# Evacuating the transposed query and key stacks from PSUM straight into their row buffers, with one on-chip DMA per side for the repeated rows

A Trainium2 kernel in raw Bass, reviewed for correctness before it was run.

## The reference

~~~python
import numpy as np
import jax
import jax.numpy as jnp
def _softmax(x, axis=-1):
    return jax.nn.softmax(x, axis=axis)
def _gelu(x):
    return jax.nn.gelu(x, approximate=True)
def _silu(x):
    return jax.nn.silu(x)
def _sigmoid(x):
    return jax.nn.sigmoid(x)
def _layernorm(x, axis=-1, eps=1e-05):
    m = jnp.mean(x, axis=axis, keepdims=True)
    v = jnp.var(x, axis=axis, keepdims=True)
    return (x - m) / jnp.sqrt(v + eps)
def _scatter_add(tgt, idx, src, axis=0):
    return tgt.at[idx].add(src)
def _segment_sum(src, seg, n):
    return jax.ops.segment_sum(src, seg, n)
kernel_name = 'mk_flamingo_gated_d1_seqx_r4_f8da83'
def setup_inputs(seed: int=0):
    np.random.seed(seed)
    _w = jnp.asarray
    def _rec_inputs():
        import jax
        import jax.numpy as jnp
        _rk = jax.random.key(seed)
        x = 7.22e-05 + 1 * jax.random.normal(jax.random.fold_in(_rk, 1), (64, 128, 256), jnp.float32)
        _lenS = 128 - jax.random.randint(jax.random.fold_in(_rk, 7), (64,), 0, max(1, 128 // 4) + 1, jnp.int32)
        _lenS2 = 128 - jax.random.randint(jax.random.fold_in(_rk, 8), (64,), 0, max(1, 128 // 4) + 1, jnp.int32)
        _ctx_1024P = jax.random.normal(jax.random.fold_in(_rk, 11), (64, 16, 256), jnp.float32)
        _ctx_1024c = jax.random.dirichlet(jax.random.fold_in(_rk, 511), 0.3 * jnp.ones((16,), jnp.float32), (64, 128))
        _ctx_1024t = jnp.einsum('bsk,bkd->bsd', _ctx_1024c, _ctx_1024P)
        _ctx_1024t = _ctx_1024t * jax.lax.rsqrt(jnp.mean(jnp.square(_ctx_1024t)) + 1e-12) * 0.953939
        ctx_1024 = 4.13588e-05 + 0.999923 * (_ctx_1024t + 0.3 * jax.random.normal(jax.random.fold_in(_rk, 611), (64, 128, 256), jnp.float32))
        _g = jax.random.normal(jax.random.fold_in(_rk, 9001), (2, 1), jnp.float32)
        _g = jnp.sign(_g) * jnp.maximum(jnp.abs(_g), 1.0) + (_g == 0) * 1.0
        g_xattn = _g[0]
        g_ffn = _g[1]
        return (x, ctx_1024, g_xattn, g_ffn)
    x, ctx_1024, g_xattn, g_ffn = _rec_inputs()
    def _L0_xattn_setup():
        import jax, jax.numpy as jnp
        import numpy as np
        NUM_HEADS = 16
        key = jax.random.key(seed)
        kq, kk, kv = jax.random.split(key, 3)
        B, S, E = (4, 512, 256)
        Q = jax.random.normal(kq, (B, S, E), dtype=jnp.float32)
        K = jax.random.normal(kk, (B, S, E), dtype=jnp.float32)
        V = jax.random.normal(kv, (B, S, E), dtype=jnp.float32)
        return {'Q': Q, 'K': K, 'V': V}
    _L0_xattn_all = _L0_xattn_setup()
    _L0_xattn_in = {k: v for k, v in _L0_xattn_all.items() if k in ()}
    del _L0_xattn_all
    def _L0_ffn_setup():
        import jax, jax.numpy as jnp
        import numpy as np
        N_BLOCKS = 16
        BLOCK = 64
        TOP_K = N_BLOCKS // 4
        key = jax.random.key(seed)
        ks = jax.random.split(key, 7)
        D, H = (256, 1024)
        s = lambda k, shape, scale: jax.random.normal(k, shape, dtype=jnp.float32) * scale
        return {'x': s(ks[0], (4, 1024, D), 1.0), 'w_router': s(ks[1], (D, N_BLOCKS), 0.03), 'b_router': s(ks[2], (N_BLOCKS,), 0.01), 'w1': s(ks[3], (H, D), 0.03), 'b1': s(ks[4], (H,), 0.01), 'w2': s(ks[5], (D, H), 0.03), 'b2': s(ks[6], (D,), 0.01)}
    _L0_ffn_all = _L0_ffn_setup()
    _L0_ffn_in = {k: v for k, v in _L0_ffn_all.items() if k in ('w_router', 'b_router', 'w1', 'b1', 'w2', 'b2')}
    del _L0_ffn_all
    return {'x': x, 'ctx_1024': ctx_1024, 'g_xattn': g_xattn, 'g_ffn': g_ffn, 'L0_ffn_w_router': _L0_ffn_in['w_router'], 'L0_ffn_b_router': _L0_ffn_in['b_router'], 'L0_ffn_w1': _L0_ffn_in['w1'], 'L0_ffn_b1': _L0_ffn_in['b1'], 'L0_ffn_w2': _L0_ffn_in['w2'], 'L0_ffn_b2': _L0_ffn_in['b2']}
def reference(x, ctx_1024, g_xattn, g_ffn, L0_ffn_w_router, L0_ffn_b_router, L0_ffn_w1, L0_ffn_b1, L0_ffn_w2, L0_ffn_b2):
    import jax
    import jax.numpy as jnp
    def _L0_xattn_ref(Q, K, V):
        import jax, jax.numpy as jnp
        import numpy as np
        NUM_HEADS = 16
        B, S, E = Q.shape
        H = NUM_HEADS
        d_k = E // H
        q = Q.reshape(B, S, H, d_k).transpose(0, 2, 1, 3)
        k = K.reshape(B, S, H, d_k).transpose(0, 2, 1, 3)
        v = V.reshape(B, S, H, d_k).transpose(0, 2, 1, 3)
        scale = 1.0 / np.sqrt(d_k).astype(np.float32)
        scores = jnp.einsum('bhqd,bhkd->bhqk', q, k) * scale
        causal_mask = jnp.tril(jnp.ones((S, S), dtype=bool))
        scores = jnp.where(causal_mask, scores, jnp.finfo(scores.dtype).min)
        attn = jax.nn.softmax(scores, axis=-1)
        out = jnp.einsum('bhqk,bhkd->bhqd', attn, v)
        return out.transpose(0, 2, 1, 3).reshape(B, S, E)
    def _L0_ffn_ref(x, w_router, b_router, w1, b1, w2, b2):
        import jax, jax.numpy as jnp
        import numpy as np
        N_BLOCKS = 16
        BLOCK = 64
        TOP_K = N_BLOCKS // 4
        orig_shape = x.shape
        D = orig_shape[-1]
        xf = x.reshape(-1, D)
        prob = jax.nn.softmax(xf @ w_router + b_router, axis=-1)
        _, idx = jax.lax.top_k(prob, TOP_K)
        mask = (idx[:, :, None] == jnp.arange(N_BLOCKS)[None, None, :]).any(axis=1)
        mask = mask.astype(x.dtype)
        w1b = w1.reshape(N_BLOCKS, BLOCK, D)
        b1b = b1.reshape(N_BLOCKS, BLOCK)
        w2b = jnp.transpose(w2.reshape(D, N_BLOCKS, BLOCK), (1, 2, 0))
        h = jax.nn.relu(jnp.einsum('nd,ebd->neb', xf, w1b) + b1b[None])
        y = jnp.einsum('neb,ebd,ne->nd', h, w2b, mask)
        y = y + b2[None, :]
        return y.reshape(orig_shape)
    x = x + jnp.tanh(g_xattn[0]) * _L0_xattn_ref(_layernorm(x, axis=-1), ctx_1024, ctx_1024)
    x = x + jnp.tanh(g_ffn[0]) * _L0_ffn_ref(_layernorm(x, axis=-1), L0_ffn_w_router, L0_ffn_b_router, L0_ffn_w1, L0_ffn_b1, L0_ffn_w2, L0_ffn_b2)
    return x
_drawn_inputs = setup_inputs
def setup_inputs(seed=0):
    import zlib
    import numpy as np
    out = dict(_drawn_inputs(seed))
    spreads = {}
    factors = {'L0_ffn_b_router': 3.368, 'L0_ffn_b1': 22.703, 'L0_ffn_b2': 7.084}
    for name, (base, spread) in spreads.items():
        noise = np.random.default_rng([zlib.crc32(name.encode()), seed]).standard_normal(out[name].shape)
        drawn = base * np.exp(spread * noise) if base else spread * noise
        out[name] = jnp.asarray(drawn.astype(out[name].dtype))
    for name, factor in factors.items():
        out[name] = (out[name] * factor).astype(out[name].dtype)
    return out
~~~

## The kernel before

This version passed the check below.

Parts that the change does not touch are left out, as marked.

~~~python
from contextlib import ExitStack
import numpy as np
import concourse.bass as bass
from concourse import mybir
ALU = mybir.AluOpType
ACT = mybir.ActivationFunctionType
F32 = mybir.dt.float32
F32R = mybir.dt.float32r
BF16 = mybir.dt.bfloat16
AX_X = mybir.AxisListType.X
P = 128
HEADS = 16
SLOTS = 6
PARTS = 3
BANKS, BANK = 8, 512
GROUP = 4
PAIR = 2
PAD = 32
BLOCKS, TOP_K = 16, 4
LN_EPS = 1e-5
NEG = -(2.0 ** 126)
EXP_LOW = -87.33
TAKEN = -1.0e30
FILLER = 1.0e30
MADE = 4
Q_SLOTS = {"high": slice(0, 4, 3), "mid": slice(1, 2), "low": slice(2, 3)}
K_SLOTS = {"high": slice(0, 3, 2), "mid": slice(1, 2), "low": slice(3, 4)}
Q_REPEATED, K_REPEATED = 0, 1
LOAD_AHEAD = 5
FFN_LAG = 6
class Queue:
    def __init__(self):
        self.number = {}
        self.begin(None, None)
    def begin(self, engine, semaphore):
        self.engine, self.semaphore, self.count, self.waited = engine, semaphore, 0, {}
    def run(self, emit, *product):
        if product:
            self.count += 1
            self.number[product] = self.count
        if self.engine is not None:
            instruction = emit(self.engine)
            if product:
                instruction.then_inc(self.semaphore, 1)
    def wait(self, maker, *product):
        if self.engine is not None:
            self.wait_semaphore(maker.semaphore_of(), maker.number[product])
    def wait_semaphore(self, semaphore, value):
        if self.engine is not None and self.waited.get(semaphore.name, 0) < value:
            self.engine.wait_ge(semaphore, value)
            self.waited[semaphore.name] = value
    def settle(self):
        if self.count:
            self.wait_semaphore(self.done, self.count)
    def semaphore_of(self):
        return self.done
def build(nc, A_x, A_ctx, A_g_xattn, A_g_ffn, A_w_router, A_b_router, A_w1T, A_b1, A_w2T, A_b2, out):
    N, S, D = A_x.shape
    HID = A_w1T.shape[1]
    HD = D // HEADS
    BLOCK = HID // BLOCKS
    KC = D // P
    HC = HID // P
    STACK = SLOTS * HD
    MAX_ROW = STACK + 1
    HALF = S // 2
    GROUPS = N // GROUP
    HB = BANK // S
    HEAD_OF = [2 * n for n in range(HEADS // 2)] + [2 * n + 1 for n in range(HEADS // 2)]
    MADE_ROWS = MADE * HD
    PAIRS_S = HEADS // 2 * S
    VW = HD + 1
    SCALE = float(HD) ** -0.5
    assert S == P and N % GROUP == 0 and HEADS // HB == 4 and MAX_ROW + PARTS <= P and HC == 8 and 2 * MADE_ROWS == P
    ctx = ExitStack()
    with ctx:
        def sb(name, shape, dt):
            return ctx.enter_context(nc.sbuf_tensor(name, shape, dt))
        def sem(name):
            return ctx.enter_context(nc.semaphore(name))
        banks = [ctx.enter_context(nc.psum_tensor(f"bank{i}", [P, BANK], F32)) for i in range(BANKS)]
        ident = sb("ident", [P, P], F32)
        ident16 = sb("ident16", [P, P], BF16)
        causal = sb("causal", [P, HB, S], BF16)
        half_power = sb("half_power", [P, 1], F32)
        gates = sb("gates", [P, 2], F32)
# ... lines 87 to 98 left out
        XS, CS, GS, VS = 8, 4, 8, 4
        x_in = sb("x_in", [P, XS, D], F32)
        c_in = sb("c_in", [P, CS, D], F32)
        stats1 = sb("stats1", [P, 2, 6], F32)
        mv1 = sb("mv1", [P, 2, 2], F32)
        ve1 = sb("ve1", [P, 2, 1], F32)
        rstd1 = sb("rstd1", [P, 2, 1], F32)
        qn = sb("qn", [P, 2, D], F32)
        q_rest = sb("q_rest", [P, 2, D], F32)
        k_rest = sb("k_rest", [P, 2, D], F32)
        q_stack = sb("q_stack", [P, 2, HEADS, MADE, HD], BF16)
        k_stack = sb("k_stack", [P, 2, HEADS, MADE, HD], BF16)
        q_made = sb("q_made", [P, 2, PAIRS_S], BF16)
        k_made = sb("k_made", [P, 2, PAIRS_S], BF16)
        v_ones = sb("v_ones", [P, VS, HEADS * VW + PAD - VW], F32)
        qT = sb("qT", [P, 2, HEADS * S], BF16)
        kT = sb("kT", [P, 2, HEADS * S], BF16)
        neg_max = sb("neg_max", [P, 2, HEADS], F32)
        max_rest = sb("max_rest", [P, 2, 2, HEADS], F32)
        max_parts = sb("max_parts", [P, 2, PARTS, HEADS], BF16)
        maxT = sb("maxT", [PARTS * HEADS, 2, S], BF16)
        weights = sb("weights", [P, 2, HEADS, S], F32)
        oT = sb("oT", [P, 2, BANK], F32)
        gain = sb("gain", [P, 2, 2, HEADS], F32)
        att = sb("att", [P, D], F32)
        x2 = sb("x2", [P, 2, D], F32)
# ... lines 125 to 135 left out
        top8 = sb("top8", [P, GROUP, 8], F32)
        shifted = sb("shifted", [P, GROUP, BLOCKS], F32)
        below = sb("below", [P, GROUP, BLOCKS + 4], F32)
        chosen = sb("chosen", [P, GROUP, 8], F32)
# ... lines 140 to 146 left out
        b1_row = y_out[0:1].rearrange("p a b d -> p (a b d)")
        pe, act, dve, pool = (Queue() for _ in range(4))
        for queue, name in ((pe, "pe_done"), (act, "act_done"), (dve, "dve_done"), (pool, "pool_done")):
            queue.done = sem(name)
        sync = Queue()
        sync.done = sem("sync_done")
        x_landed = [sem(f"x_landed{i}") for i in range(XS // PAIR)]
        c_landed = [sem(f"c_landed{i}") for i in range(CS // PAIR)]
        gates_landed = sem("gates_landed")
        small_landed = sem("small_landed")
        w_landed = sem("w_landed")
        b1_landed = sem("b1_landed")
        q_landed = [sem(f"q_landed{i}") for i in range(2)]
        k_landed = [sem(f"k_landed{i}") for i in range(2)]
        max_landed = [sem(f"max_landed{i}") for i in range(2)]
        y_stored = [sem(f"y_stored{i}") for i in range(2)]
        def landed(semaphores, b):
            turn, n = divmod(b // PAIR, len(semaphores))
            return semaphores[n], 16 * (turn + 1)
        STACK_DMAS = 4
        def stack_landed(semaphores, b):
            return semaphores[b % 2], 16 * STACK_DMAS * (b // 2 + 1)
        def heads_view(ap):
            return ap.rearrange("p (h d) -> p h d", d=HD)
        def weight_pieces(i):
            n, turn = divmod(i, 3)
            if n not in (0, 1) or turn == 2:
                return []
            high, low = ((w1_high, w1_low), (w2_high, w2_low))[n]
            high, low = (t[:].rearrange("p c n -> p (c n)") for t in (high, low))
            size = KC * HID // 4
            cols = [slice((2 * turn + m) * size, (2 * turn + m + 1) * size) for m in range(2)]
            return [(f"w{n + 1}", 2 * turn + m, w_stage[:, c], high[:, c], low[:, c]) for m, c in enumerate(cols)]
        def ffn_phase(i):
            g, phase = divmod(i - FFN_LAG, GROUP)
            return (g, phase) if 0 <= g < GROUPS else (None, None)
        def router_group(i):
            b = i - 2
            return b // GROUP if 0 <= b < N and b % GROUP == GROUP - 1 else None
        FIRST, LAST = -3, GROUP * (GROUPS - 1) + FFN_LAG + 3
        ITERATIONS = range(FIRST, LAST + 1)
        bank_of = {}
        def tensor_program(q):
            ring = []
            def take(name, *freed_by):
                n = len(ring)
                bank_of[name] = n % BANKS
                if n >= BANKS:
                    q.wait(*ring[n - BANKS])
                ring.append(freed_by)
                return banks[n % BANKS]
            def mm(*product, **args):
                q.run(lambda e: e.matmul(**args), *product)
            def tr(out_, in_, identity, *product):
                q.run(lambda e: e.transpose(out_, in_, identity), *product)
            def stacks_transposed(b):
                s = b % 2
                for side, stack, maker, name in (("q", q_stack, dve, "q low"), ("k", k_stack, pool, "k low")):
                    q.wait(maker, name, b)
                    bank = take((side + "T", b), dve if side == "q" else act, side + "T", b)[:].bitcast(BF16)
                    for h in range(0, HEADS, 2):
                        last = (side + "T", b) if h == HEADS - 2 else ()
                        tr(bank[:, h // 2 * S:(h // 2 + 1) * S],
                           stack[:, s, h:h + 2].rearrange("p h s d -> p (h s d)"), ident16[:], *last)
            def scores(b):
                s = b % 2
                q.wait_semaphore(*stack_landed(q_landed, b))
                q.wait_semaphore(*stack_landed(k_landed, b))
                for u in range(HEADS // HB):
                    bank = take(("score", b, u), dve, "max", b, u)
                    for j in range(HB):
                        h = u * HB + j
                        cols = slice(h * S, (h + 1) * S)
                        mm(out=bank[:, j * S:(j + 1) * S], lhsT=qT[0:MAX_ROW, s, cols],
                           rhs=kT[0:MAX_ROW, s, cols], start=j == 0, stop=False)
                    per_head = bank[:].rearrange("p (h k) -> p h k", k=S)
                    for half in range(2):
                        own = slice(half * HALF, (half + 1) * HALF)
                        last = ("score", b, u) if half else ()
                        mm(*last, out=per_head[own, :, own], lhsT=ident16[:, own], rhs=causal[:, :, own],
                           start=False, stop=True, tile_position=(0, half * HALF))
            def max_transposed(b):
                s = b % 2
                q.wait(dve, "max low", b)
                bank = take(("maxT", b), dve, "maxT", b)[:].bitcast(BF16)
                tr(bank[0:PARTS * HEADS, 0:S], max_parts[:, s].rearrange("p a h -> p (a h)"),
                   ident16[:], "maxT", b)
            def shifted_scores(b):
                s = b % 2
                q.wait_semaphore(max_landed[s], 16 * (b // 2 + 1))
                for u in range(HEADS // HB):
                    bank = take(("shifted", b, u), act, "exp", b, u)
                    for j in range(HB):
                        h = u * HB + j
                        cols = slice(h * S, (h + 1) * S)
                        last = ("shifted", b, u) if j == HB - 1 else ()
                        mm(*last, out=bank[:, j * S:(j + 1) * S], lhsT=kT[0:MAX_ROW + PARTS, s, cols],
                           rhs=qT[0:MAX_ROW + PARTS, s, cols], start=True, stop=True)
# ... lines 245 to 257 left out
            def out_transposed(b):
                s = b % 2
                bank = take(("o", b), dve, "att", b)
                q.wait(act, "oT", b)
                for g in range(HEADS // HB):
                    last = ("o", b) if g == HEADS // HB - 1 else ()
# ... lines 264 to 271 left out
            def router_logits(g):
                bank = take(("logitT", g), act, "logitT", g)
                q.wait(act, "xT", g * GROUP + GROUP - 1)
                for c in range(KC):
                    for t in range(GROUP):
# ... lines 277 to 280 left out
            def logits_back(g):
                bank = take(("logit", g), dve, "logit", g)
                q.wait(act, "logitT", g)
                tr(bank[:, 0:P], logitT[:], ident[:], "logit", g)
            def unused_transposed(g):
# ... lines 286 to 288 left out
            def hidden(g, c):
# ... lines 290 to 300 left out
                if c == 0:
                    q.wait(dve, "unusedT", g)
                    q.wait(pool, "select", GROUP - 1, 2)
                    q.wait_semaphore(b1_landed, 16 * (1 + GROUP))
# ... lines 305 to 332 left out
            for i in ITERATIONS:
# ... lines 334 to 344 left out
                if g is not None:
                    if g == 0:
                        q.wait_semaphore(small_landed, 16 * (KC + 2))
# ... lines 348 to 356 left out
                if i + 1 == 0:
                    q.wait(pool, "causal mask")
                    q.wait(pool, "kT rows")
                    q.wait(dve, "qT rows")
                work = [(shifted_scores, i), (scores, i + 1)]
                for stage, b in work[::-1] if i < FFN_LAG - 1 else work:
                    if 0 <= b < N:
                        stage(b)
        def scalar_program(q):
            def cast(stack, slots, source, s):
                n = len(range(*slots.indices(SLOTS)))
                q_in = heads_view(source).unsqueeze(2).to_broadcast([P, HEADS, n, HD])
                return lambda e: e.copy(stack[:, s, :, slots, :], q_in)
            def q_cast(b, part):
                s = b % 2
                if part == "high":
                    q.wait(dve, "qn", b)
                    if b >= 2:
                        q.wait(pe, "qT", b - 2)
                    q.run(cast(q_stack, Q_SLOTS["high"], qn[:, s], s), "q high", b)
                else:
                    q.wait(dve, "q rest", b)
                    q.run(cast(q_stack, Q_SLOTS["mid"], q_rest[:, s], s), "q mid", b)
            def k_cast(b, part):
                s = b % 2
                if part == "high":
                    q.wait_semaphore(*landed(c_landed, b))
                    if b >= 2:
                        q.wait(pe, "kT", b - 2)
                    q.run(cast(k_stack, K_SLOTS["high"], c_in[:, b % CS], s), "k high", b)
                else:
                    q.wait(pool, "k rest", b)
                    q.run(cast(k_stack, K_SLOTS["mid"], k_rest[:, s], s), "k mid", b)
            def k_evacuated(b):
                q.wait(pe, "kT", b)
                if b >= 2:
                    q.wait_semaphore(*stack_landed(k_landed, b - 2))
                bank = banks[bank_of[("kT", b)]][:].bitcast(BF16)
                q.run(lambda e: e.copy(k_made[:, b % 2, :], bank), "kT", b)
            def exponentials(b):
                s = b % 2
                if b >= 2:
                    q.wait(pe, "oT", b - 2)
                for u in range(HEADS // HB):
                    q.wait(pe, "shifted", b, u)
                    bank = banks[bank_of[("shifted", b, u)]]
                    q.run(lambda e: e.activation(
                        weights[:, s, u * HB:(u + 1) * HB, :].rearrange("p h q -> p (h q)"), bank[:],
                        ACT.Exp, scale=SCALE), "exp", b, u)
            def relu_high(g, c):
                q.wait(pe, "hidden", g, c)
                if g >= 1:
                    q.wait(pe, "ffn", g - 1, GROUP - 1)
                bank = banks[bank_of[("hidden", g, c)]]
                q.run(lambda e: e.activation(h_high[:, c, :], bank[:], ACT.Relu), "h high", g, c)
            def ffn_piece(i, n):
                g, phase = ffn_phase(i)
                if g is not None and phase < 2:
                    relu_high(g, phase * 4 + n)
            def weights_high(i):
                for name, m, stage, high, _ in weight_pieces(i):
                    q.wait_semaphore(w_landed, 16 if name == "w1" else 32)
                    q.run(lambda e: e.copy(high, stage), name + " high", m)
                if i == 2:
                    q.wait_semaphore(b1_landed, 16)
                    q.run(lambda e: e.copy(b1_parts[:, 0], b1_row), "b1 high")
                if i == 5:
                    q.wait(pool, "b1 rest")
                    q.run(lambda e: e.copy(b1_parts[:, 1], b1_row), "b1 mid")
            for i in ITERATIONS:
                if 0 <= i - 1 < N:
                    exponentials(i - 1)
                if 0 <= i + 1 < N:
                    k_evacuated(i + 1)
                if 0 <= i + 2 < N:
                    k_cast(i + 2, "high")
                ffn_piece(i, 0)
                if 0 <= i - 2 < N:
                    b = i - 2
                    g, t = divmod(b, GROUP)
                    q.wait(pe, "xT", b)
                    if b >= GROUP:
                        q.wait(dve, "xT low", b - 1)
                        q.wait(pe, "logitT", g - 1)
                    bank = banks[bank_of[("xT", b)]]
                    q.run(lambda e: e.copy(xT[:, :, t, :], bank[:, 0:D].rearrange("p (c s) -> p c s", s=S)),
                          "xT", b)
                if 0 <= i + 2 < N:
# ... lines 445 to 447 left out
                if 0 <= i - 1 < N:
                    b = i - 1
                    q.wait(pe, "oT", b)
                    bank = banks[bank_of[("oT", b)]]
                    q.run(lambda e: e.copy(oT[:, b % 2, :], bank[:]), "oT", b)
                g = router_group(i)
                if g is not None:
                    q.wait(pe, "logitT", g)
                    bank = banks[bank_of[("logitT", g)]]
                    q.run(lambda e: e.copy(logitT[:], bank[:, 0:S]), "logitT", g)
                if 0 <= i + 2 < N:
                    q_cast(i + 2, "mid")
# ... lines 460 to 462 left out
                if i == 0:
                    q.wait_semaphore(gates_landed, 32)
                    q.run(lambda e: e.activation(tanh_g[:], gates[:], ACT.Tanh), "tanh")
        def vector_program(q):
# ... lines 467 to 481 left out
            def layernorm_stats(b):
                q.wait_semaphore(*landed(x_landed, b))
# ... lines 484 to 489 left out
            def q_remainder(b):
                s = b % 2
                q.wait(act, "q high", b)
                q.run(lambda e: e.tensor_tensor(heads_view(q_rest[:, s]), heads_view(qn[:, s]),
                                                q_stack[:, s, :, 0, :], ALU.subtract), "q rest", b)
            def q_lowest(b):
                s = b % 2
                q.wait(act, "q mid", b)
                q.run(lambda e: e.tensor_tensor(q_stack[:, s, :, 2, :], heads_view(q_rest[:, s]),
                                                q_stack[:, s, :, 1, :], ALU.subtract), "q low", b)
            def row_maximum(b):
                s = b % 2
                for u in range(HEADS // HB):
                    q.wait(pe, "score", b, u)
                    bank = banks[bank_of[("score", b, u)]]
                    q.run(lambda e: e.tensor_reduce(
                        out=neg_max[:, s, u * HB:(u + 1) * HB], in_=bank[:].rearrange("p (h k) -> p h k", h=HB),
                        axis=AX_X, op=ALU.max, negate=True), "max", b, u)
            def maximum_parts(b):
                s = b % 2
                parts, rest = max_parts[:, s], max_rest[:, s]
                q.wait(q, "max", b, HEADS // HB - 1)
                if b >= 2:
                    q.wait(pe, "maxT", b - 2)
                q.run(lambda e: e.tensor_copy(parts[:, 0], neg_max[:, s]), "max high", b)
                q.wait(q, "max high", b)
                q.run(lambda e: e.tensor_tensor(rest[:, 0], neg_max[:, s], parts[:, 0], ALU.subtract), "max rest", b)
                q.wait(q, "max rest", b)
                q.run(lambda e: e.tensor_copy(parts[:, 1], rest[:, 0]), "max mid", b)
                q.wait(q, "max mid", b)
                q.run(lambda e: e.tensor_tensor(parts[:, 2], rest[:, 0], parts[:, 1], ALU.subtract), "max low", b)
            def maximum_rows(b):
                s = b % 2
                q.wait(pe, "maxT", b)
                if b >= 2:
                    q.wait_semaphore(max_landed[s], 16 * (b // 2))
                bank = banks[bank_of[("maxT", b)]][0:PARTS * HEADS, :].bitcast(BF16)
                q.run(lambda e: e.tensor_copy(maxT[:, s, :], bank[:, 0:S]), "maxT", b)
            def q_evacuated(b):
                q.wait(pe, "qT", b)
                if b >= 2:
                    q.wait_semaphore(*stack_landed(q_landed, b - 2))
                bank = banks[bank_of[("qT", b)]][:].bitcast(BF16)
                q.run(lambda e: e.tensor_copy(q_made[:, b % 2, :], bank), "qT", b)
            def attention_added(b):
                s = b % 2
                q.wait(pe, "o", b)
                bank = banks[bank_of[("o", b)]][:].rearrange("p (h d) -> p h d", d=PAD)
                q.run(lambda e: e.reciprocal(gain[:, s, 0].unsqueeze(2), bank[:, :, HD:HD + 1]), "1/sum", b)
                q.wait(q, "1/sum", b)
                if b == 0:
                    q.wait(act, "tanh")
                q.run(lambda e: e.tensor_scalar(gain[:, s, 1], gain[:, s, 0], tanh_g[:, 0:1], None, ALU.mult),
                      "gain", b)
                q.wait(q, "gain", b)
                in_heads = att[:].rearrange("p (h o d) -> p o h d", o=2, d=HD)
                q.run(lambda e: e.tensor_tensor(
                    in_heads, bank[:, :, 0:HD].rearrange("p (o h) d -> p o h d", o=2),
                    gain[:, s, 1].rearrange("p (o h) -> p o h", o=2).unsqueeze(3)
                    .to_broadcast([P, 2, HEADS // 2, HD]), ALU.mult), "att", b)
                q.wait(q, "att", b)
                if b >= 2:
# ... lines 552 to 555 left out
            def normalised_again(b):
                s = b % 2
                q.wait(pool, "rstd2", b)
                if b >= 2:
                    q.wait(pe, "xT", b - 2)
                q.run(lambda e: e.tensor_scalar(xn[:, s], x2[:, s], mv2[:, s, 0:1], rstd2[:, s],
                                                ALU.subtract, ALU.mult), "xn", b)
            def x_parts(b):
                g, t = divmod(b, GROUP)
                gs = g % 2
                q.wait(act, "xT", b)
                if g >= 2 and t == 0:
                    q.wait(pe, "hidden", g - 2, HC - 1)
                q.run(lambda e: e.tensor_copy(xT_high[:, gs, :, t, :], xT[:, :, t, :]), "xT high", b)
                q.wait(q, "xT high", b)
                q.run(lambda e: e.tensor_tensor(xT_low[:, gs, :, t, :], xT[:, :, t, :],
                                                xT_high[:, gs, :, t, :].bitcast(F32), ALU.subtract), "xT low", b)
            def relu_low(g, c):
                q.wait(act, "h high", g, c)
                bank = banks[bank_of[("hidden", g, c)]]
                q.run(lambda e: e.scalar_tensor_tensor(h_low[:, c, :], bank[:], 0.0, h_high[:, c, :].bitcast(F32),
                                                       ALU.max, ALU.subtract), "h low", g, c)
            def finished(g, t):
                b = g * GROUP + t
                pair = b // 2
                q.wait(pe, "ffn", g, t)
                if b % 2 == 0 and pair >= 2:
                    q.wait_semaphore(y_stored[pair % 2], 16 * (pair // 2))
                if b == 0:
                    q.wait(act, "tanh")
                q.wait(pool, "x2 b2", b)
                bank = banks[bank_of[("ffn", g, t)]]
# ... lines 588 to 597 left out
            def route(g):
                q.wait(pe, "logit", g)
                bank = banks[bank_of[("logit", g)]][:, 0:P].rearrange("p (t e) -> p t e", e=PAD)
                if g == 0:
                    q.wait_semaphore(small_landed, 16 * (KC + 2))
# ... lines 603 to 609 left out
                largest = top8[:, :, 0:1]
                q.run(lambda e: e.tensor_tensor(shifted[:], logit[:], largest.to_broadcast([P, GROUP, BLOCKS]),
                                                ALU.subtract), "shifted", g)
                q.run(lambda e: e.tensor_tensor(top_rest[:], top8[:, :, 0:TOP_K],
                                                largest.to_broadcast([P, GROUP, TOP_K]), ALU.subtract), "top rest", g)
                q.wait(q, "shifted", g)
                q.run(lambda e: e.tensor_scalar(below[:, :, 0:BLOCKS], shifted[:], EXP_LOW, None, ALU.max), "below", g)
                q.wait(q, "top rest", g)
                q.run(lambda e: e.tensor_scalar(chosen[:, :, 0:TOP_K], top_rest[:], EXP_LOW, None, ALU.max),
# ... lines 619 to 621 left out
                    q.run(lambda e: e.match_replace(out=marked[:, t, :], in_to_replace=chosen[:, t, :],
                                                    in_values=below[:, t, :], imm_value=TAKEN), "marked", g, t)
                q.wait(q, "marked", g, GROUP - 1)
                q.run(lambda e: e.tensor_scalar(unused[:, :, 0:BLOCKS], marked[:, :, 0:BLOCKS], TAKEN, -1.0,
                                                ALU.is_equal, ALU.add), "unused", g)
            q.run(lambda e: e.memset(half_power[:], -0.5), "half_power")
            constants()
            for i in ITERATIONS:
                if 0 <= i < N:
                    row_maximum(i)
                    maximum_parts(i)
                if 0 <= i + 1 < N:
                    q_evacuated(i + 1)
                if 0 <= i + 3 < N:
                    layernorm_stats(i + 3)
                if 0 <= i + 2 < N:
                    normalised(i + 2)
                if 0 <= i - 2 < N:
                    x_parts(i - 2)
                ffn_piece(i, 0)
                if 0 <= i + 2 < N:
                    q_remainder(i + 2)
                ffn_piece(i, 1)
                if 0 <= i < N:
                    maximum_rows(i)
# ... lines 647 to 657 left out
                if g is not None:
                    q.wait(pe, "unusedT", g)
                    bank = banks[bank_of[("unusedT", g)]][:].bitcast(BF16)
                    q.run(lambda e: e.tensor_copy(unusedT[:, g % 2, :], bank[:, 0:S]), "unusedT", g)
                if i == 1:
                    q.wait_semaphore(small_landed, 16 * (KC + 2))
                    q.wait(act, "tanh")
                    q.run(lambda e: e.tensor_scalar(gated_b2[:], b2_all[:], tanh_g[:, 1:2], None, ALU.mult), "gated b2")
        def pool_program(q):
# ... lines 667 to 671 left out
            def k_remainder(b):
                s = b % 2
                q.wait(act, "k high", b)
                q.run(lambda e: e.tensor_tensor(heads_view(k_rest[:, s]), heads_view(c_in[:, b % CS, :]),
                                                k_stack[:, s, :, 0, :], ALU.subtract), "k rest", b)
            def k_lowest(b):
                s = b % 2
                q.wait(act, "k mid", b)
                q.run(lambda e: e.tensor_tensor(k_stack[:, s, :, 3, :], heads_view(k_rest[:, s]),
                                                k_stack[:, s, :, 1, :], ALU.subtract), "k low", b)
            def values(b):
                q.wait_semaphore(*landed(c_landed, b))
                if b >= VS:
                    q.wait(pe, "oT", b - VS)
                v = v_ones[:, b % VS, 0:HEADS * VW].rearrange("p (h w) -> p h w", w=VW)
                q.run(lambda e: e.tensor_copy(v[:, :, 0:HD], heads_view(c_in[:, b % CS, :])), "v", b)
            def causal_weights(b):
                s = b % 2
                for half in range(2):
                    w = weights[:, s, half * 2 * HB:(half + 1) * 2 * HB, :]
                    q.wait(act, "exp", b, half * 2 + 1)
                    q.run(lambda e: e.affine_select(out=w, in_=w, compare_op=ALU.is_ge, fill=0.0, base=0,
                                                    pattern=[[0, 2 * HB], [1, S]], channel_multiplier=-1),
# ... lines 695 to 716 left out
            def weights_low(i):
                for name, m, stage, high, low in weight_pieces(i):
                    q.wait(act, name + " high", m)
                    q.run(lambda e: e.tensor_tensor(low, stage, high.bitcast(F32), ALU.subtract), name + " low", m)
                if i == 4:
                    q.wait(act, "b1 high")
                    q.run(lambda e: e.tensor_tensor(b1_row, b1_row, b1_parts[:, 0], ALU.subtract), "b1 rest")
                if i == 5:
                    q.wait(act, "b1 mid")
                    q.run(lambda e: e.tensor_tensor(b1_parts[:, 2], b1_row, b1_parts[:, 1], ALU.subtract),
                          "b1 parts")
# ... lines 728 to 769 left out
        def sync_program(q):
            def dma(semaphore, dst, src):
                q.run(lambda e: e.dma_start(dst, src).then_inc(semaphore, 16))
            def load(n):
                tiles = slice(n * PAIR, (n + 1) * PAIR)
                xs, cs = n % (XS // PAIR), n % (CS // PAIR)
                if n * PAIR >= CS:
                    b = n * PAIR - CS + PAIR - 1
                    q.wait(pool, "k rest", b)
                    q.wait(pool, "v", b)
                dma(c_landed[cs], c_in[:, cs * PAIR:(cs + 1) * PAIR, :], A_ctx[tiles].rearrange("b p d -> p b d"))
                if n * PAIR >= XS:
                    q.wait(dve, "x2", n * PAIR - XS + PAIR - 1)
                dma(x_landed[xs], x_in[:, xs * PAIR:(xs + 1) * PAIR, :], A_x[tiles].rearrange("b p d -> p b d"))
            def stacks(b):
                s = b % 2
                if b >= 2:
                    q.wait(pe, "shifted", b - 2, HEADS // HB - 1)
                for maker, name, made, rows, semaphore, repeated in (
                        (dve, "qT", q_made, qT, q_landed[s], Q_REPEATED),
                        (act, "kT", k_made, kT, k_landed[s], K_REPEATED)):
                    q.wait(maker, name, b)
                    for odd in range(2):
                        first, cols = odd * MADE_ROWS, slice(odd * PAIRS_S, (odd + 1) * PAIRS_S)
                        dma(semaphore, rows[0:MADE_ROWS, s, cols], made[first:first + MADE_ROWS, s, :])
                        first += repeated * HD
                        dma(semaphore, rows[MADE_ROWS:STACK, s, cols],
                            made[first:first + STACK - MADE_ROWS, s, :])
            load(0)
            dma(gates_landed, gates[:, 0:1], A_g_xattn.partition_broadcast(P))
            dma(gates_landed, gates[:, 1:2], A_g_ffn.partition_broadcast(P))
            dma(small_landed, b2_all[:], A_b2.partition_broadcast(P))
            dma(small_landed, br_all[:], A_b_router.partition_broadcast(P))
            dma(b1_landed, b1_row, A_b1.rearrange("(o n) -> o n", o=1))
            q.wait(dve, "w_router zero")
            for c in range(KC):
                dma(small_landed, w_router[:, c, 0:BLOCKS], A_w_router[c * P:(c + 1) * P, :])
            load(1)
            dma(w_landed, w_stage[:].rearrange("p (c n) -> p c n", c=KC), A_w1T.rearrange("(c p) n -> p c n", p=P))
            for i in ITERATIONS:
                b = i + LOAD_AHEAD
                if b >= 2 * PAIR and b % PAIR == 0 and b < N:
                    load(b // PAIR)
                if i == 2:
                    q.wait(pool, "w1 low", 3)
                    dma(w_landed, w_stage[:].rearrange("p (c n) -> p c n", c=HC),
                        A_w2T.rearrange("(c p) n -> p c n", p=P))
                if 0 <= i + 1 < N:
                    stacks(i + 1)
                if 0 <= i < N:
                    q.wait(dve, "maxT", i)
                    dma(max_landed[i % 2], qT[MAX_ROW:MAX_ROW + PARTS, i % 2, :], maxT[:, i % 2, :])
                if i == GROUP + 1:
                    q.wait(pool, "select", GROUP - 1, 2)
                    q.wait(pool, "b1 parts")
                    for t in range(GROUP):
                        row = PAD * t + BLOCKS
                        dma(b1_landed, select[row:row + PARTS, t, :], b1_parts[:].rearrange("o a n -> o (a n)"))
                g, phase = ffn_phase(i)
                if g is not None and phase >= 2:
                    t = (phase - 2) * 2
                    b = g * GROUP + t
                    q.wait(dve, "y", g, t + 1)
                    dma(y_stored[b // 2 % 2], out[b:b + 2].rearrange("b p d -> p b d"), y_out[:, b // 2 % 2])
            for n, semaphore in enumerate(y_stored):
                q.wait_semaphore(semaphore, 16 * len(range(n, N // 2, 2)))
        programs = ((pe, tensor_program), (act, scalar_program), (dve, vector_program),
                    (pool, pool_program), (sync, sync_program))
        for queue, program in programs:
# ... lines 839 to 847 left out
_INS = [("x", "x"), ("ctx", "ctx_1024"), ("g_xattn", "g_xattn"), ("g_ffn", "g_ffn"),
        ("w_router", "L0_ffn_w_router"), ("b_router", "L0_ffn_b_router"), ("w1T", "L0_ffn_w1"),
        ("b1", "L0_ffn_b1"), ("w2T", "L0_ffn_w2"), ("b2", "L0_ffn_b2")]
def kernel(**inputs):
# ... lines 852 to 855 left out
    for name, key in _INS:
        a = np.asarray(inputs[key])
        a = np.ascontiguousarray(a.T if name in ("w1T", "w2T") else a)
        arrays[f"in_{name}"] = a
        args.append(nc.dram_tensor(f"in_{name}", a.shape, mybir.dt.from_np(a.dtype), kind="ExternalInput").ap())
    out = nc.dram_tensor("out_y", arrays["in_x"].shape, F32, kind="ExternalOutput").ap()
# ... lines 862 to 865 left out
~~~

## The change

The change removes the staging buffers `q_made` and `k_made`. The Vector and Scalar engines now copy each 64-partition half of a transposed bank directly into rows 0 to 63 of `qT` or `kT`: even heads into the first column half, odd heads into the second. Vector takes the even half of q, and Scalar takes the odd half of q and both halves of k. The sync queue then needs only one DMA per side to repeat 32 rows into rows 64 to 95, instead of four, and the x/ctx loads are issued after these more urgent transfers.

~~~diff
--- before.py
+++ after.py
@@ -107,10 +107,8 @@
         q_rest = sb("q_rest", [P, 2, D], F32)
         k_rest = sb("k_rest", [P, 2, D], F32)
         q_stack = sb("q_stack", [P, 2, HEADS, MADE, HD], BF16)
         k_stack = sb("k_stack", [P, 2, HEADS, MADE, HD], BF16)
-        q_made = sb("q_made", [P, 2, PAIRS_S], BF16)
-        k_made = sb("k_made", [P, 2, PAIRS_S], BF16)
         v_ones = sb("v_ones", [P, VS, HEADS * VW + PAD - VW], F32)
         qT = sb("qT", [P, 2, HEADS * S], BF16)
         kT = sb("kT", [P, 2, HEADS * S], BF16)
         neg_max = sb("neg_max", [P, 2, HEADS], F32)
@@ -162,11 +160,19 @@
         y_stored = [sem(f"y_stored{i}") for i in range(2)]
         def landed(semaphores, b):
             turn, n = divmod(b // PAIR, len(semaphores))
             return semaphores[n], 16 * (turn + 1)
-        STACK_DMAS = 4
         def stack_landed(semaphores, b):
-            return semaphores[b % 2], 16 * STACK_DMAS * (b // 2 + 1)
+            return semaphores[b % 2], 16 * (b // 2 + 1)
+        def heads_of(odd):
+            return slice(odd * PAIRS_S, (odd + 1) * PAIRS_S)
+        def stack_evacuated(q, copy, side, b, odd):
+            rows = qT if side == "q" else kT
+            q.wait(pe, side + "T", b)
+            if b >= 2:
+                q.wait(pe, "shifted", b - 2, HEADS // HB - 1)
+            bank = banks[bank_of[(side + "T", b)]][odd * MADE_ROWS:(odd + 1) * MADE_ROWS, :].bitcast(BF16)
+            q.run(lambda e: copy(e)(rows[0:MADE_ROWS, b % 2, heads_of(odd)], bank), side + "T", b, odd)
         def heads_view(ap):
             return ap.rearrange("p (h d) -> p h d", d=HD)
         def weight_pieces(i):
             n, turn = divmod(i, 3)
@@ -202,9 +208,9 @@
             def stacks_transposed(b):
                 s = b % 2
                 for side, stack, maker, name in (("q", q_stack, dve, "q low"), ("k", k_stack, pool, "k low")):
                     q.wait(maker, name, b)
-                    bank = take((side + "T", b), dve if side == "q" else act, side + "T", b)[:].bitcast(BF16)
+                    bank = take((side + "T", b), act, side + "T", b, 1)[:].bitcast(BF16)
                     for h in range(0, HEADS, 2):
                         last = (side + "T", b) if h == HEADS - 2 else ()
                         tr(bank[:, h // 2 * S:(h // 2 + 1) * S],
                            stack[:, s, h:h + 2].rearrange("p h s d -> p (h s d)"), ident16[:], *last)
@@ -386,14 +392,8 @@
                     q.run(cast(k_stack, K_SLOTS["high"], c_in[:, b % CS], s), "k high", b)
                 else:
                     q.wait(pool, "k rest", b)
                     q.run(cast(k_stack, K_SLOTS["mid"], k_rest[:, s], s), "k mid", b)
-            def k_evacuated(b):
-                q.wait(pe, "kT", b)
-                if b >= 2:
-                    q.wait_semaphore(*stack_landed(k_landed, b - 2))
-                bank = banks[bank_of[("kT", b)]][:].bitcast(BF16)
-                q.run(lambda e: e.copy(k_made[:, b % 2, :], bank), "kT", b)
             def exponentials(b):
                 s = b % 2
                 if b >= 2:
                     q.wait(pe, "oT", b - 2)
@@ -426,9 +426,11 @@
             for i in ITERATIONS:
                 if 0 <= i - 1 < N:
                     exponentials(i - 1)
                 if 0 <= i + 1 < N:
-                    k_evacuated(i + 1)
+                    stack_evacuated(q, lambda e: e.copy, "q", i + 1, 1)
+                    stack_evacuated(q, lambda e: e.copy, "k", i + 1, 0)
+                    stack_evacuated(q, lambda e: e.copy, "k", i + 1, 1)
                 if 0 <= i + 2 < N:
                     k_cast(i + 2, "high")
                 ffn_piece(i, 0)
                 if 0 <= i - 2 < N:
@@ -524,14 +526,8 @@
                 if b >= 2:
                     q.wait_semaphore(max_landed[s], 16 * (b // 2))
                 bank = banks[bank_of[("maxT", b)]][0:PARTS * HEADS, :].bitcast(BF16)
                 q.run(lambda e: e.tensor_copy(maxT[:, s, :], bank[:, 0:S]), "maxT", b)
-            def q_evacuated(b):
-                q.wait(pe, "qT", b)
-                if b >= 2:
-                    q.wait_semaphore(*stack_landed(q_landed, b - 2))
-                bank = banks[bank_of[("qT", b)]][:].bitcast(BF16)
-                q.run(lambda e: e.tensor_copy(q_made[:, b % 2, :], bank), "qT", b)
             def attention_added(b):
                 s = b % 2
                 q.wait(pe, "o", b)
                 bank = banks[bank_of[("o", b)]][:].rearrange("p (h d) -> p h d", d=PAD)
@@ -630,9 +626,9 @@
                 if 0 <= i < N:
                     row_maximum(i)
                     maximum_parts(i)
                 if 0 <= i + 1 < N:
-                    q_evacuated(i + 1)
+                    stack_evacuated(q, lambda e: e.tensor_copy, "q", i + 1, 0)
                 if 0 <= i + 3 < N:
                     layernorm_stats(i + 3)
                 if 0 <= i + 2 < N:
                     normalised(i + 2)
@@ -780,22 +776,15 @@
                 dma(c_landed[cs], c_in[:, cs * PAIR:(cs + 1) * PAIR, :], A_ctx[tiles].rearrange("b p d -> p b d"))
                 if n * PAIR >= XS:
                     q.wait(dve, "x2", n * PAIR - XS + PAIR - 1)
                 dma(x_landed[xs], x_in[:, xs * PAIR:(xs + 1) * PAIR, :], A_x[tiles].rearrange("b p d -> p b d"))
-            def stacks(b):
-                s = b % 2
-                if b >= 2:
-                    q.wait(pe, "shifted", b - 2, HEADS // HB - 1)
-                for maker, name, made, rows, semaphore, repeated in (
-                        (dve, "qT", q_made, qT, q_landed[s], Q_REPEATED),
-                        (act, "kT", k_made, kT, k_landed[s], K_REPEATED)):
-                    q.wait(maker, name, b)
-                    for odd in range(2):
-                        first, cols = odd * MADE_ROWS, slice(odd * PAIRS_S, (odd + 1) * PAIRS_S)
-                        dma(semaphore, rows[0:MADE_ROWS, s, cols], made[first:first + MADE_ROWS, s, :])
-                        first += repeated * HD
-                        dma(semaphore, rows[MADE_ROWS:STACK, s, cols],
-                            made[first:first + STACK - MADE_ROWS, s, :])
+            def rows_repeated(b):
+                s = b % 2
+                for side, rows, semaphore, first in (("q", qT, q_landed[s], Q_REPEATED * HD),
+                                                     ("k", kT, k_landed[s], K_REPEATED * HD)):
+                    q.wait(dve if side == "q" else act, side + "T", b, 0)
+                    q.wait(act, side + "T", b, 1)
+                    dma(semaphore, rows[MADE_ROWS:STACK, s, :], rows[first:first + STACK - MADE_ROWS, s, :])
             load(0)
             dma(gates_landed, gates[:, 0:1], A_g_xattn.partition_broadcast(P))
             dma(gates_landed, gates[:, 1:2], A_g_ffn.partition_broadcast(P))
             dma(small_landed, b2_all[:], A_b2.partition_broadcast(P))
@@ -806,20 +795,20 @@
                 dma(small_landed, w_router[:, c, 0:BLOCKS], A_w_router[c * P:(c + 1) * P, :])
             load(1)
             dma(w_landed, w_stage[:].rearrange("p (c n) -> p c n", c=KC), A_w1T.rearrange("(c p) n -> p c n", p=P))
             for i in ITERATIONS:
-                b = i + LOAD_AHEAD
-                if b >= 2 * PAIR and b % PAIR == 0 and b < N:
-                    load(b // PAIR)
                 if i == 2:
                     q.wait(pool, "w1 low", 3)
                     dma(w_landed, w_stage[:].rearrange("p (c n) -> p c n", c=HC),
                         A_w2T.rearrange("(c p) n -> p c n", p=P))
                 if 0 <= i + 1 < N:
-                    stacks(i + 1)
+                    rows_repeated(i + 1)
                 if 0 <= i < N:
                     q.wait(dve, "maxT", i)
                     dma(max_landed[i % 2], qT[MAX_ROW:MAX_ROW + PARTS, i % 2, :], maxT[:, i % 2, :])
+                b = i + LOAD_AHEAD
+                if b >= 2 * PAIR and b % PAIR == 0 and b < N:
+                    load(b // PAIR)
                 if i == GROUP + 1:
                     q.wait(pool, "select", GROUP - 1, 2)
                     q.wait(pool, "b1 parts")
                     for t in range(GROUP):
~~~

## The check

The check is the build for the chip, then a run in the instruction-level simulator with its race detector on. The run must end, and the outputs must be finite and agree with the reference within bounds. The ways it can end:

A. it passes
B. a data race: two accesses to the same memory (SBUF, PSUM or DRAM) that nothing orders, a PSUM bank conflict among them
C. a semaphore race: a wait that different increments can meet, or an increment or clear that is not ordered with a wait and can change what the wait sees
D. deadlock or hang: instructions wait on each other for ever, whether the build finds the cycle, the simulator stops, or the run times out
E. NaN or inf turns up in an output or on the way
F. wrong values: finite, but they differ from the reference by more than the check allows
G. a read of memory that was never written or still holds another tile's data, or an access out of bounds
H. the build refuses the kernel: no space, an operand or instruction that the hardware rules do not allow, or a check of the builder such as low-precision accumulation
I. the chip stops the program with an error

## The review, before the run

**Layout: safe.** `MADE_ROWS` is 64 and `PAIRS_S` is 1024. A bank viewed as bf16 is [128, 1024], with even heads on partitions 0–63 and odd heads on 64–127. Each copy is [64, 1024] into `rows[0:64, s, heads_of(odd)]`, the same columns the old DMAs filled. The repeated rows are 0:32 for q and 16:48 for k, as before. Narrow PSUM reads are legal, and the outputs go to SBUF.

**Semaphore counts: safe.** There is one DMA of 16 per tile and side, and two semaphores by parity. `16 * (b // 2 + 1)` matches.

**Reuse of `qT`/`kT`: safe.**
- Both copying engines wait for `pe "shifted", b - 2`. PE reaches that only after `scores(b-2)` waited on both `stack_landed`, so the old repeat DMA has finished reading.
- Sync no longer waits on PE, but it waits on `act qT b 1`, which carries the same order to rows 64–95 and 97–99.
- The repeat DMA waits for both halves.
- DVE and ACT write disjoint columns.

**Moved `load`: safe.** Tile i+3 for DVE is loaded at sync trip i-2 or earlier. `load` needs products of trip i that do not depend on it. No cycle was found.

**DVE and ACT reading one bank at once: probably safe.** They use different quadrants (0–63 and 64–127). The Trainium skill's PSUM page puts collisions at bank × quadrant.

**Release of the q bank: least trust.** The q bank now has two readers: DVE for partitions 0–63 (`"qT", b, 0`) and ACT for 64–127 (`"qT", b, 1`). The ring keeps one release per bank, now `take((side + "T", b), act, side + "T", b, 1)`. For k both reads are on ACT in order, so the second covers the first. For q nothing here names the DVE read. The old code waited on `dve "qT", b`. Safety therefore depends on another path reaching PE before the eighth later take.

Candidate paths in trip i, where qT(i+1) is transposed:
- `scores(i+1)` waits on `q_landed`, and `shifted_scores(i)` waits on `max_landed`. Both imply the DVE copy, but both stand at the end of the PE trip.
- `max_transposed(i)` waits on `dve "max low", i`. DVE issues that just before the q copy, so it proves nothing. The releases of the score banks (`"max", i, u`) are earlier still.
- `out_transposed(i-1)` waits on `act oT`. ACT appears to issue that after `q high` of tile i+2, which waits on `dve "qn"`, later than the copy. This covers the middle of the run only while i+2 < N, and only if the eighth take is no earlier than "o".

Takes after qT in a trip with FFN phase 0 or 1 are kT, xT, maxT, oT, o and four hidden banks. That is nine before `shifted_scores`, if the stacks are transposed first in the trip, as the consumers' order suggests. The eighth reuses the q bank before either late wait.

Take i = 62. `divmod(62 - 6, 4)` is (14, 0), so four hidden banks are taken. Tile 63 is evacuated, but tile 64 does not exist, so no `qn` or `q high` gives the indirect order. The group's `unusedT` and `xT low` come from DVE trip 61. PE then writes that bank after `act qT 63 1` alone, while DVE's read of partitions 0–63 has no edge to the write. If "o" comes after all the hidden banks, the same gap opens as early as i = 6.

Timing would usually let the copy finish first, so the values would be right. A detector that asks for an ordering edge would still report the read against the write. What remains open is the omitted part of the PE loop: two takes ahead of the stack transposes would close the gap.

**Numerics: unchanged.** The same bf16 parts are copied.

Chances: A 0.30, B 0.61, C 0.01, D 0.03, E 0.005, F 0.015, G 0.01, H 0.015, I 0.005.

Forecast: B.

## The result

The version failed with a data race.

~~~text
PsumBankConflict: PSUM bank conflict (core 0): PE WRITE(bank3) and the earlier DVE READ(bank3) both use PSUM bank 3, partitions 0-31, and nothing orders them: the earlier instruction is DVE instruction #1899 and engine PE is only synchronized with DVE instructions through #1898. Two engines may not access one 2048-byte PSUM bank within the same 32-partition quadrant at the same time, reads included and whether or not their bytes overlap (here partitions 0-63 on DVE and 0-127 on PE): the bank is one single-ported RAM per partition and the hardware does not arbitrate. On trn2 the NEFF runs to completion and NRT reports TRAINIUM_NC_ERROR_TYPE_PSUM_COLLISION (NRT_EXEC_COMPLETED_WITH_ERR, code 1004), a colliding read can return corrupted data and a colliding Activation or DVE write is mostly dropped; measured for every pairing of a PE write, an Activation read or write and a DVE read or write in one block, clean across quadrants and across banks. Order the two with a semaphore wait, or put them on different banks. (neuron-cc's scheduler fences such pairs, in a pass concourse does not run; Tile serializes the accesses to each PSUM bank.)
Prior Instruction I-14755 : DVE TensorCopy wait:S[pe_done]>=1084 out=[dt.bfloat16@qT_set+2048:[[4096, 64], [1, 1024]]] in=[dt.bfloat16@bank3_set:[[1024, 64], [1, 1024]]]  update:S[dve_done]++1
Current Instruction I-8741 :  PE Matmult out=[dt.float32@bank3_set:[[512, 128], [1, 512]]] in=[dt.float32r@xT_high_set:[[2048, 128], [1, 512]], dt.float32r@w1_high_set+256:[[2048, 128], [1, 128]]] start_tensor_calc=True stop_tensor_calc=False tile_size=(128, 128) tile_position=(0, 0) 
~~~

## The repair

A later version passed the same check. Against the failing version:

~~~diff
--- before.py
+++ after.py
@@ -188,34 +188,36 @@
             return (g, phase) if 0 <= g < GROUPS else (None, None)
         def router_group(i):
             b = i - 2
             return b // GROUP if 0 <= b < N and b % GROUP == GROUP - 1 else None
         FIRST, LAST = -3, GROUP * (GROUPS - 1) + FFN_LAG + 3
         ITERATIONS = range(FIRST, LAST + 1)
         bank_of = {}
         def tensor_program(q):
             ring = []
-            def take(name, *freed_by):
+            def take(name, *freed_by, also=None):
                 n = len(ring)
                 bank_of[name] = n % BANKS
                 if n >= BANKS:
-                    q.wait(*ring[n - BANKS])
-                ring.append(freed_by)
+                    for last_read in ring[n - BANKS]:
+                        q.wait(*last_read)
+                ring.append((freed_by, also) if also else (freed_by,))
                 return banks[n % BANKS]
             def mm(*product, **args):
                 q.run(lambda e: e.matmul(**args), *product)
             def tr(out_, in_, identity, *product):
                 q.run(lambda e: e.transpose(out_, in_, identity), *product)
             def stacks_transposed(b):
                 s = b % 2
                 for side, stack, maker, name in (("q", q_stack, dve, "q low"), ("k", k_stack, pool, "k low")):
                     q.wait(maker, name, b)
-                    bank = take((side + "T", b), act, side + "T", b, 1)[:].bitcast(BF16)
+                    also = (dve, "qT", b, 0) if side == "q" else None
+                    bank = take((side + "T", b), act, side + "T", b, 1, also=also)[:].bitcast(BF16)
                     for h in range(0, HEADS, 2):
                         last = (side + "T", b) if h == HEADS - 2 else ()
                         tr(bank[:, h // 2 * S:(h // 2 + 1) * S],
                            stack[:, s, h:h + 2].rearrange("p h s d -> p (h s d)"), ident16[:], *last)
             def scores(b):
                 s = b % 2
                 q.wait_semaphore(*stack_landed(q_landed, b))
                 q.wait_semaphore(*stack_landed(k_landed, b))
                 for u in range(HEADS // HB):
~~~

## Which parts matter

Each of these was run through the same check:

- only the part of the repair at lines 197 to 197 (from `def take(name, *freed_by):`) of the failing version: failed with a data race, as before
- the repair without its part at lines 201 to 202 (from `q.wait(*ring[n - BANKS])`) of the failing version: failed with a data race, as before
- the repair without its part at lines 212 to 212 (from `bank = take((side + "T", b), act, side + "T", b, 1)[:].bitcast(BF16)`) of the failing version: failed with a data race, as before

## Why

**The fault.** Before the change one engine emptied each q bank, and the bank was released on `dve if side == "q" else act, side + "T", b`. After it, the q bank has two readers. DVE reads partitions 0–63 through `stack_evacuated(q, lambda e: e.tensor_copy, "q", i + 1, 0)`. ACT reads partitions 64–127 through the call with `"q", i + 1, 1`.

The ring still keeps a single release per bank, `take((side + "T", b), act, side + "T", b, 1)`. No wait for the DVE read is attached to the bank. For k that one release is enough, because ACT makes both reads in order.

**Where it happens.** The message gives the DVE output as `qT_set+2048`, with rows of 4096 elements. That is slot 1, first column half, so an odd tile. The PE write reads `xT_high_set` with no offset and `w1_high_set+256`, which is the third hidden chunk of an even group.

The DVE wait `pe_done>=1084` fixes the trip, assuming one product per name, the trip offsets the other programs show, and the stacks transposed first in each trip. After trip 61, PE has made:
- 63 qT, 63 kT, 252 score, 248 shifted, 62 maxT, 61 oT, 61 o and 60 xT, which is 870;
- 112 hidden, 56 ffn, and 45 for logitT, logit and unusedT of 15 groups, which is 213.

The sum is 1083, so the transpose of tile 63 in trip 62 is product 1084. There `divmod(62 - 6, 4)` is (14, 0), so group 14's hidden chunks 0–3 fall in that trip.

**Why PE gets there unordered.** After qT(63) the takes are kT, hidden 0, xT, hidden 1, maxT, oT, o and then hidden 2. Hidden 2 is the eighth take and reuses the bank; the one release that its take waits for is `act "qT", 63, 1`.

PE's newest knowledge of DVE comes from `q.wait(dve, "max low", b)` in `max_transposed`. On DVE, "max low" is the last instruction of `maximum_parts(i)`, immediately before the q copy. That matches "only synchronized with DVE instructions through #1898" for a copy numbered #1899. The waits that do imply the copy, on `q_landed` and `max_landed`, stand at the end of the PE trip.

Earlier hidden trips drew no report. The likely cover is ACT's cast of q for tile i+2, which waits on `dve "qn"`, a DVE instruction after the copy, and which ACT issues before "oT". Trip 62 is the only trip with i+1 < 64 and i+2 ≥ 64. The ACT lines at that point are left out, so this part is inferred.

**The repair.** `take` gains `also`, the ring stores a tuple of last reads, a loop waits on each of them, and the q call passes `(dve, "qT", b, 0)`. PE then waits for both readers before it reuses the bank. This is a real semaphore edge from the read to the write, so it cures the fault rather than silencing the check.

The runs agree. The new signature alone still races. Without the storing and waiting lines, the extra release is accepted but ignored. Without the q call's part, nobody supplies it. Both parts that were left out in turn are needed; the signature was not left out in a run, but the q call needs it to pass `also`.

The repair leaves the direct row copies, the single repeat DMA per side and the moved `load` as they were, and the check passes, so they are not the cause.

**Not settled.** The exact PE statement order and the cover in earlier trips rest partly on lines left out. The message shows a missing order; it does not show that the two accesses overlapped in time.

## On a chip

Yes, whenever the accesses overlap: the Trainium skill's PSUM page says a TensorE write against a VectorE read in one bank and quadrant raises `PSUM_COLLISION`, ends with status 1004 and mostly gives the reader wrong data. A later copy would read hidden values in place of q rows, which follows from the code. Whether the DVE copy would ever run that late on a chip is not shown.

## The review in hindsight

The review was right in both the letter and the place. The deciding step was to ask what the single release names after the reads were split: "For q nothing here names the DVE read."

It then did not stop at the missing name but tested each indirect path. Its remark that DVE issues "max low" "just before the q copy, so it proves nothing" is exactly the #1898 and #1899 of the message. Its list of takes, counted in the order given, puts the eighth at hidden chunk 2, the chunk the PE instruction computes.

It also picked trip 62, where tile 64 does not exist and the cover through the next tile's cast disappears. The `pe_done` count supports that trip. Its alternative, a gap as early as i = 6 if "o" came after the hidden banks, was stated as conditional and did not occur. No real flaw stands out.

## What to carry to other kernels

When a change splits the evacuation of one PSUM bank between two engines, check that the bank's reuse waits for the last read of each engine, not of one. Test any indirect ordering at the last trips of the loop, where the next tile's work that carried the order no longer exists. Two reads in different quadrants do not collide with each other, but a later 128-partition matmul write touches the quadrants of both.
